# A change to a kernel

A Trainium2 kernel in raw Bass. Each change is traced through the code before it is run; then its result is given, and at the end why.

## The inputs

From the reference program:

~~~python
kernel_name = 'mk_adaln_d1_jaxref_r2_f5b9ad'
~~~

The reference program's inputs, by name, type and shape:

~~~text
L0_attn_x: float32 [2, 4096, 512]
L0_attn_win_f: float32 [2048, 512]
L0_attn_wconv_f: float32 [1024, 1, 4]
L0_attn_bconv_f: float32 [1024]
L0_attn_wx_f: float32 [64, 1024]
L0_attn_wdt_f: float32 [1024, 32]
L0_attn_bdt_f: float32 [1024]
L0_attn_Alog_f: float32 [1024, 16]
L0_attn_Dp_f: float32 [1024]
L0_attn_wout_f: float32 [512, 1024]
L0_attn_win_b: float32 [2048, 512]
L0_attn_wconv_b: float32 [1024, 1, 4]
L0_attn_bconv_b: float32 [1024]
L0_attn_wx_b: float32 [64, 1024]
L0_attn_wdt_b: float32 [1024, 32]
L0_attn_bdt_b: float32 [1024]
L0_attn_Alog_b: float32 [1024, 16]
L0_attn_Dp_b: float32 [1024]
L0_attn_wout_b: float32 [512, 1024]
L0_attn_wproj: float32 [512, 1024]
L0_attn_bproj: float32 [512]
L0_ffn_weight: float32 [512, 512]
L0_ffn_bias: float32 [512]
L0_c: float32 [2, 512]
L0_wmod: float32 [512, 3072]
~~~

## The kernel

This version passes the check below. Parts that the changes do not touch are left out, as marked.

~~~python
import concourse.bass as bass
from concourse import mybir
from contextlib import ExitStack
ACT = mybir.ActivationFunctionType
ALU = mybir.AluOpType
AX = mybir.AxisListType
EXP_LN = "natural_log_exp_and_others"
SILU = "silu_and_others"
f32 = mybir.dt.float32
u32 = mybir.dt.uint32
f8 = mybir.dt.float8e4
P = 128
D = 512
DI = 1024
N = 16
TAPS = 4
RANK = 32
L = 4096
NB = 2
ROWS = NB * L
T = 512
TT = T // P
KD = D // P
MT = DI // P
NQ = N // 2
POS = MT * NQ
CH_DIR = ROWS // T
CHUNKS = 2 * CH_DIR
CH_SEQ = L // T
HALO = TAPS - 1
W_U = T + HALO
BLK = 32
NBLK = D // BLK
FP6_MAX = 7.5
EPS = 1e-5
GRID = 64.0
TURNED = (1, 5, 9)
ASIDE = (3, 4, 7, 11)
LATE = 3
SIDE = tuple(sorted(TURNED + ASIDE))
STRAIGHT = [n for n in range(N) if n not in SIDE]
NS, NA, NT = len(STRAIGHT), len(ASIDE), len(TURNED)
COPIES = ((3, 4), (7,), (11,))
KEPT_WITH = {n: ns[-1] for ns in COPIES for n in ns}
JOINS = {n: min(KEPT_WITH[n] // 2 + LATE, NQ - 1) for n in ASIDE}
HC, HR, HV = 4, 4, 3
TURN = 8
AHEAD = 4
GROUP = 32
NG = P // GROUP
assert MT * NS % HC == 0 and HR == NA and HV == NT
assert all(b - a == ns[1] - ns[0] for ns in (*COPIES, TURNED) for a, b in zip(ns, ns[1:]))
assert sorted(n for ns in COPIES for n in ns) == sorted(ASIDE)
GENERAL = [
    ("D1", (0,), 0), ("Z0", (1, 2), 1), ("O0", (2, 2, 3, 3, 4, 4, 5, 5), 0), ("O1", (6, 6, 7, 7, 9, 9, 10, 10), 0),
# ... lines 56 to 60 left out
    ("U7", (43, 43), 1), ("C6", (45,), 0), ("D7", (47,), 1), ("C7", (48,), 0), ("Z6", (49, 50), 1),
    ("X", (50, 51, 53, 54), 0), ("K", (56,), 1), ("D0", (56,), 0), ("Z7", (58, 59), 0), ("H0", (58,), 1),
    ("H1", (60,), 1), ("H2", (61,), 0), ("H3", (62,), 1),
]
OWN_BANK = 2
PER_TILE = [(f"Y{(j - 1) % MT}", (j * NQ,), OWN_BANK) for j in range(MT)]
PER_TILE += [(f"T{j * N + n}", (j * NQ + n // 2 + 1,), OWN_BANK) for j in range(MT) for n in TURNED]
FIRST = {kind: k for k, kind in enumerate("YDZT")}
SCHEDULE = sorted(GENERAL + PER_TILE, key=lambda entry: (entry[1][0], FIRST.get(entry[0][0], len(FIRST))))
EV = len(SCHEDULE)
AT = {name: at for name, at, bank in SCHEDULE}
BANK = {name: bank for name, at, bank in SCHEDULE}
BY_END = [name for name, at, bank in sorted(SCHEDULE, key=lambda entry: entry[1][-1])]
NUM = {name: e for e, name in enumerate(BY_END)}
LAST = {}
# ... lines 76 to 78 left out
MIDWAY = [f"Z{j}" for j in range(MT)] + [f"T{j * N + TURNED[-1]}" for j in range(MT)]
TAKE = {name: at[-1] + (2 if name[0] in "ZTUCDXK" else 1) for name, at, bank in SCHEDULE}
assert all(TAKE[name] <= POS - 1 for name in TAKE)
BY_ACT = [name for name in sorted(AT, key=lambda name: (TAKE[name], name not in MIDWAY, NUM[name])) if name[0] != "Y"]
EVA = len(BY_ACT)
NUM_ACT = {name: e for e, name in enumerate(BY_ACT)}
GATED = {7: (("Z", 0),), 15: (("Z", 1),), 23: (("Z", 2),), 31: (("C", 0), ("Z", 3)), 39: (("C", 2), ("Z", 4)),
# ... lines 86 to 89 left out
PROLOGUE = (["H0", "H1", "H2", "H3", "U0", "U1", "U2", "C0", "U3", "C1", "U4", "C2", "U5", "C3", "U6", "C4", "U7", "C5",
             "C6", "C7", "X", "K", "D0", "H0'", "H1'", "H2'", "H3'"])
PRO = len(PROLOGUE)
PRO_NUM = {name: e for e, name in enumerate(PROLOGUE)}
assert all(LAST[name][0][0] != "Y" for name in LAST if LAST[name][1])
RING = 2
NORM_POS = 50
C_SCALE, C_SHIFT, C_KEEP, C_KEEP_PREV, C_ROWS = 0, KD, 2 * KD, 2 * KD + 1, 2 * KD + 2
MODC = C_ROWS + 2 * TT
XR, XS = ROWS // P, ROWS // P // 2
def setup_stage(nc, io, dram):
    with ExitStack() as ctx:
        sb = lambda name, shape, dt=f32: ctx.enter_context(nc.sbuf_tensor(name, shape, dt))
        sem = lambda name: ctx.enter_context(nc.semaphore(name))
# ... lines 104 to 119 left out
        pf = ctx.enter_context(nc.psum_tensor("su_pf", [P, CH_DIR, 2 * TT], f32))
        pp = ctx.enter_context(nc.psum_tensor("su_ps", [P, 4, D], f32))
        pm = ctx.enter_context(nc.psum_tensor("su_pm", [P, 3 * KD, NB], f32))
# ... lines 123 to 135 left out
        BY = XR // 8
        def load_rows(engine, k):
            engine.dma_start(xs[:, k * BY % XS:k * BY % XS + BY, :],
                             io["x"][k * BY * P:(k + 1) * BY * P, :].rearrange("(t p) d -> p t d", p=P)).then_inc(x_loaded[k], 16)
# ... lines 140 to 195 left out
        def _(act):
# ... lines 197 to 216 left out
            for a in range(2):
                ins = act.copy(modt[:, CH_DIR:CHUNKS, C_ROWS + a * TT:C_ROWS + (a + 1) * TT], pf[:, ::-1, a * TT:(a + 1) * TT][:, :, ::-1])
            ins.then_inc(table_made, 1)
        @block.tensor
# ... lines 221 to 277 left out
            def read_rows(k):
                dve.wait_ge(x_loaded[k], 16)
                for t in range(BY):
                    ins = nc.vector.bn_stats(row_stats[:, k * BY + t, :], xs[:, (k * BY + t) % XS, :])
                ins.then_inc(rows_read, 1)
            def add_rows(k):
                dve.wait_ge(rows_read, k + 1)
                for t in range(BY):
                    ins = nc.vector.bn_aggr(mv[:, k * BY + t, :], row_stats[:, k * BY + t, :])
                ins.then_inc(rows_made, 1)
# ... lines 288 to 307 left out
def scan_stage(nc, io, dram):
    with ExitStack() as ctx:
        sb = lambda name, shape, dt=f32: ctx.enter_context(nc.sbuf_tensor(name, shape, dt))
        ps = lambda name, shape: ctx.enter_context(nc.psum_tensor(name, shape, f32))
        sem = lambda name: ctx.enter_context(nc.semaphore(name))
# ... lines 313 to 326 left out
        Bb, Cb = sb("Bb", [P, N, T]), sb("Cb", [P, N, T])
        sp_a, sp_r = sb("sp_a", [P, T]), sb("sp_r", [P, T])
        delta, du = sb("delta", [P, 2, T]), sb("du", [P, 2, T])
        dBu = sb("dBu", [P, AHEAD, 2, T])
        hC, hR = sb("hC", [P, HC, T]), sb("hR", [P, HR, T])
        hV, turned = sb("hV", [P, HV, T]), sb("turned", [P, NT, T])
        CT = sb("CT", [P, 2, TT, N])
        yt = sb("yt", [P, T])
        state = sb("state", [P, MT * N])
        scans = ps("scans", [P, 4, T])
        h, dA = scans[:, 0, :], [scans[:, k + 1, :] for k in range(3)]
# ... lines 338 to 354 left out
        dl_exp, dl_ln, delta_made, du_made = sem("dl_exp"), sem("dl_ln"), sem("delta_made"), sem("du_made")
        dA_made, dBu_made, h_made = sem("dA_made"), sem("dBu_made"), sem("h_made")
        hR_made, hR_used, aside_saved, turned_saved = (sem("hR_made"), sem("hR_used"), sem("aside_saved"),
                                                       sem("turned_saved"))
        hC_made, hC_used, state_saved, state_kept = (sem("hC_made"), sem("hC_used"), sem("state_saved"),
                                                     sem("state_kept"))
        yT_taken, gated = sem("yT_taken"), sem("gated")
        gain_loaded, tapped_too = sem("gain_loaded"), sem("tapped_too")
        block = ctx.enter_context(nc.Block())
        H0, C0, U0, R0, S0, A0, V0, K0, Z0, O0, DU0 = 2 * AHEAD, HC, HC, HR, 1, len(COPIES), 1, MT, 1, 16, 1
        ready = lambda i, name: i * EV + (PRO + NUM[name] + 1)
        freed = lambda i, name: i * EVA + (PRO + NUM_ACT[name] + 1)
        straight = lambda g, n: g * NS + (len([k for k in STRAIGHT if k < n]) + C0)
        aside = lambda g, n: g * NA + len([k for k in ASIDE if k < n])
        copied = lambda g, n: g * len(COPIES) + len([ns for ns in COPIES if ns[-1] <= KEPT_WITH[n]])
        KEEPING = [q for q in range(NQ) if 2 * q in STRAIGHT or 2 * q + 1 in STRAIGHT]
        kept = lambda g, q: g * len(KEEPING) + len([k for k in KEEPING if k < q])
        IN_PLACE = [n for n in STRAIGHT if n % 2]
        dA_bank = lambda v, j, n: (n + v * MT + j) % 3
        @block.sync
        def _(sp):
            def load_x(rows, row0):
                for tt in range(TT):
                    sp.dma_start(xin[:, tt, :], io[rows][bass.ds(row0 + tt * P, P), :]).then_inc(x_loaded, 16)
            def load_wu(d, m):
                sp.dma_start(win_u[:, m % RING].rearrange("p k c -> p (k c)"), io["win"][d, m]).then_inc(wu_loaded[m % RING], 16)
            def load_wt(d, m):
                sp.dma_start(wtap[:, m % RING].rearrange("p j c -> p (j c)"),
                             dram["wtap"][d, m]).then_inc(wt_loaded[m % RING], 16)
            def store_pre(par, m):
                sp.dma_start(dram["pre"][par, m][:, HALO:], pre[:, m % 2, :]).then_inc(pre_stored[m % 2], 16)
            def load_tapped(par, m, place=tapped, there=tapped_loaded):
                rows = dram["pre"][par, m].rearrange("(j c) w -> c j w", c=GROUP)
                for k in range(TAPS):
                    sp.dma_start(place[k * GROUP:(k + 1) * GROUP, :, :], rows[:, :, k:k + T]).then_inc(there, 16)
            def store_hist(par):
                sp.dma_start(dram["pre"][par].rearrange("m p w -> p m w")[:, :, 0:HALO], hist[:]).then_inc(hist_stored, 16)
            def load_comb(d, half):
                sp.dma_start(comb[:, half * TT:(half + 1) * TT, :],
                             dram["comb"][d][:, half * TT * D:(half + 1) * TT * D]).then_inc(comb_loaded[half], 16)
            def load_z(d, j):
                sp.dma_start(win_z[:, j % 2].rearrange("p k c -> p (k c)"), io["win"][d, MT + j]).then_inc(wz_loaded[j % 2], 16)
                sp.dma_start(skip[:, j % 2], dram["skip"][d, j]).then_inc(sk_loaded[j % 2], 16)
            def load_steps(d):
                sp.dma_start(wdt[:], io["wdtT"][d]).then_inc(wdt_loaded, 16)
                sp.dma_start(bdt[:], io["bdt"][:, d, :]).then_inc(wdt_loaded, 16)
            def load_BC(s, stored, last, turned, d):
                sp.dma_start(dram["bc"][s], dbc[RANK:RANK + 2 * N, :]).then_inc(dbc_stored, 16)
                sp.wait_ge(dbc_stored, stored)
                for q in range(NQ):
                    if last is not None:
                        sp.wait_ge(dBu_made, last * NQ + q + 1)
                    src = dram["bc"][s][2 * q:2 * q + 2, :].rearrange("n t -> (n t)")
                    sp.dma_start(Bb[:, 2 * q:2 * q + 2, :].rearrange("p n t -> p (n t)"),
                                 src.partition_broadcast(P)).then_inc(B_loaded[q], 16)
                    if last is not None:
                        if 2 * q in ASIDE or 2 * q + 1 in ASIDE:
                            sp.wait_ge(hR_made, aside(last, 2 * q + 2))
                        else:
                            sp.wait_ge(hC_made, straight(last, 2 * q + 2))
                    src = dram["bc"][s][N + 2 * q:N + 2 * q + 2, :].rearrange("n t -> (n t)")
                    sp.dma_start(Cb[:, 2 * q:2 * q + 2, :].rearrange("p n t -> p (n t)"),
                                 src.partition_broadcast(P)).then_inc(C_loaded[q], 16)
                    if q == NQ - 3:
                        sp.wait_ge(bg_ready, turned)
                        load_comb(d, 0)
            def chunk(i, s, rows, row0, d, d1, d2):
                for p in range(POS):
                    j, g = p // NQ, i * MT + p // NQ
                    if p == 0:
                        for m in range(RING):
                            load_wu(d1, m)
                        load_wt(d1, 0)
                    if p == AT["O3"][-1] + 1:
                        sp.wait_ge(bg_ready, ready(i, "O3"))
                        load_x(rows, row0)
                    if p == TAKE["O3"] + 2:
                        sp.wait_ge(bg_free, freed(i, "O3"))
                        sp.dma_start(gain[:], dram["gain"][:, bass.ds(i, 1), :].rearrange("p a c -> p (a c)")).then_inc(gain_loaded, 16)
                    if p == 1:
                        sp.wait_ge(bg_ready, ready(i, "Y7"))
                        load_z(d, 1)
                    if p % NQ == 1 and j > 0:
                        sp.wait_ge(bg_ready, ready(i, f"Y{j - 1}"))
                        load_z(d if j < MT - 1 else d1, (j + 1) % MT)
                    for tt in range(TT):
                        if p == TAKE[f"O{tt}"]:
                            sp.wait_ge(bg_free, freed(i, f"O{tt}"))
                            sp.dma_start(dram["part"][bass.ds(i * KD + tt, 1)].rearrange("a p t -> p (a t)"),
                                         outev[:, tt % 2, :]).then_inc(out_stored[tt % 2], 16)
# ... lines 445 to 503 left out
            for m in range(MT + 1):
# ... lines 505 to 510 left out
                if m == 0:
                    continue
                before = m - 1
                if before >= 2:
# ... lines 515 to 551 left out
            for k in range(RING):
                for loaded in (wu_loaded, wt_loaded):
                    sp.wait_ge(loaded[k], 16 * len(range(k, MT, RING)) * (CHUNKS + 1))
            for k in range(2):
                sp.wait_ge(wz_loaded[k], 64 * CHUNKS + 16 * (1 - k))
# ... lines 557 to 569 left out
        def _(pool):
            pool.memset(ident[:], 0.0).then_inc(consts_made, 1)
            pool.wait_ge(consts_made, 1)
            pool.affine_select(out=ident[:], in_=ident[:], compare_op=ALU.not_equal, fill=1.0, base=0,
                               pattern=[[-1, P]], channel_multiplier=1)
            pool.memset(state[:], 0.0)
            pool.memset(hist[:], 0.0)
            pool.memset(u[:, 1], 0.0)
            pool.memset(turned[:], 0.0)
            pool.memset(dbc[:], 0.0)
            pool.memset(z[:], 0.0).then_inc(consts_made, 1)
            for started, count in ((h_made, H0), (hC_made, C0), (hC_used, U0), (hR_used, R0), (state_saved, S0),
                                   (aside_saved, A0), (turned_saved, V0), (state_kept, K0), (z_made, Z0), (hist_made, 1), (dA_made, DU0)):
                pool.sem_inc(started, count)
            def steps(g, m, s, made):
                pool.wait_ge(dl_ln, g + 1)
                pool.tensor_tensor(delta[:, m % 2, :], sp_a[:], sp_r[:], ALU.add).then_inc(delta_made, 1)
                pool.wait_ge(delta_made, g + 1)
                if m == 0:
                    pool.wait_ge(u_made, made)
                pool.tensor_tensor(du[:, m % 2, :], delta[:, m % 2, :], u[:, s, m, :], ALU.mult).then_inc(du_made, 1)
            steps(0, 0, 0, MT)
            with pool.Fori(0, CHUNKS // TURN) as r:
                for v in range(TURN):
                    i, s = r * TURN + v, v % 2
                    for j in range(MT):
                        g = i * MT + j
                        pool.wait_ge(du_made, g + 1)
                        for q in range(NQ):
                            p = j * NQ + q
                            pool.wait_ge(h_made, g * N + 2 * (q + 1 - AHEAD) + H0)
                            if j == 0:
                                pool.wait_ge(B_loaded[q], i * 16 + 16)
                            pool.tensor_tensor(dBu[:, q % AHEAD], Bb[:, 2 * q:2 * q + 2, :],
                                               du[:, j % 2, :].unsqueeze(1).broadcast_to([P, 2, T]),
                                               ALU.mult).then_inc(dBu_made, 1)
                            for n in ASIDE:
                                if q == JOINS[n]:
                                    k = ASIDE.index(n)
                                    pool.wait_ge(aside_saved, copied(g, n) + A0)
                                    if j == 0:
                                        pool.wait_ge(C_loaded[n // 2], i * 16 + 16)
                                    pool.tensor_tensor(hR[:, k, :], hR[:, k, :], Cb[:, n, :], ALU.mult).then_inc(hR_made, 1)
                            if q == 6:
                                m, ms = (j + 1, s) if j + 1 < MT else (0, 1 - s)
# ... lines 615 to 618 left out
        def _(act):
            def take_step(made, bank, g, m):
                act.wait_ge(bg_ready, made)
                if not isinstance(g, int) or g > 0:
                    act.wait_ge(delta_made, g)
                act.activation(sp_r[:], bank[:], ACT.Relu, bias=bdt[:, m:m + 1])
                act.activation(sp_a[:], bank[:], ACT.Abs, bias=bdt[:, m:m + 1]).then_inc(bg_free, 1)
            def step_exp(taken):
                act.wait_ge(bg_free, taken)
                act.activation(sp_a[:], sp_a[:], ACT.Exp, scale=-1.0).then_inc(dl_exp, 1)
            def step_ln(g):
                act.wait_ge(dl_exp, g + 1)
                act.activation(sp_a[:], sp_a[:], ACT.Ln, bias=1.0).then_inc(dl_ln, 1)
            def take_hT(made, bank, k, slot, table):
                act.wait_ge(bg_ready, made)
                act.activation(hT[:, slot, k, :], bank[:], ACT.Identity, scale=table[:, C_SCALE + k:C_SCALE + k + 1],
                               bias=table[:, C_SHIFT + k:C_SHIFT + k + 1]).then_inc(bg_free, 1)
            def take_u(made, bank, c, m, stored):
                act.wait_ge(bg_ready, made)
                if m < 2 and not isinstance(c, int):
                    act.wait_ge(out_stored[m], c * 32 + O0)
                act.wait_ge(hist_stored, stored)
                if not isinstance(c, int) or m >= 2:
                    act.wait_ge(pre_stored[m % 2], c * 64 + (m // 2) * 16)
                act.mul(hist[:, m, :], bank[:, T - HALO:T], cur[:, C_KEEP:C_KEEP + 1]).then_inc(hist_made, 1)
                act.copy(pre[:, m % 2, :], bank[:]).then_inc(bg_free, 1)
            def take_conv(made, bank, m, s):
                act.wait_ge(bg_ready, made)
                act.activation(u[:, s, m, :], bank[:], ACT.Identity, bias=bconv[:, m:m + 1]).then_inc(bg_free, 1)
            def silu_u(taken, m, count, s):
                act.wait_ge(bg_free, taken)
                both = u[:, s, m:m + count, :].rearrange("p m t -> p (m t)")
                act.activation(both, both, ACT.Silu).then_inc(u_made, count)
            def take_z(made, bank, g):
                act.wait_ge(bg_ready, made)
                act.wait_ge(gated, g + 1)
                act.copy(z[:], bank[:]).then_inc(bg_free, 1)
            def silu_z(taken):
                act.wait_ge(bg_free, taken)
                act.activation(z[:], z[:], ACT.Silu).then_inc(z_made, 1)
            def take_dbc(made, bank):
                act.wait_ge(bg_ready, made)
                act.copy(dbc[0:RANK + 2 * N, :], bank[0:RANK + 2 * N, :]).then_inc(bg_free, 1)
            def take_CT(made, bank, slot):
                act.wait_ge(bg_ready, made)
                rows = bank[:].rearrange("p (t n) -> p t n", t=TT)
                act.copy(CT[:, slot], rows[:, :, RANK + N:RANK + 2 * N]).then_inc(bg_free, 1)
            def take_turned(made, bank, n, s):
                act.wait_ge(bg_ready, made)
                for tt in range(TT):
                    ins = act.mul(turned[:, TURNED.index(n), tt * P:(tt + 1) * P], bank[:, tt * P:(tt + 1) * P],
                                  CT[:, s, tt, n:n + 1])
                ins.then_inc(bg_free, 1)
            def take_out(made, bank, c, tt, stored):
                act.wait_ge(bg_ready, made)
                act.wait_ge(out_stored[tt % 2], stored)
                if tt < 2:
                    act.wait_ge(pre_stored[tt], c * 64 + 64)
                act.activation(outev[:, tt % 2, :], bank[:], ACT.Identity, scale=gain[:, tt:tt + 1],
                               bias=gain[:, KD + tt:KD + tt + 1]).then_inc(bg_free, 1)
            def take_yT(g, last_read):
                act.wait_ge(hC_used, straight(g + 1, 0))
                act.wait_ge(bg_ready, last_read)
                act.copy(yt[:], yT[:]).then_inc(yT_taken, 1)
            def normalize(c, tt, table):
                if tt == 0:
                    act.wait_ge(x_loaded, c * (16 * TT) + 16 * TT)
                act.activation(xin[:, tt, :], xin[:, tt, :], ACT.Identity, scale=table[:, C_ROWS + tt:C_ROWS + tt + 1],
                               bias=table[:, C_ROWS + TT + tt:C_ROWS + TT + tt + 1]).then_inc(ln_done, 1)
            def step_dA(g, j, v, n):
                if n >= 3:
                    act.wait_ge(h_made, g * N + (n - 3) + 1 + H0)
                else:
                    before = [k for k in (N - 3, N - 2, N - 1)
                              if dA_bank(*((v, j - 1) if j else ((v - 1) % TURN, MT - 1)), k) == dA_bank(v, j, n)][0]
                    if before in IN_PLACE:
                        act.wait_ge(hC_made, straight(g - 1, before + 1))
                    else:
                        act.wait_ge(h_made, g * N - N + before + 1 + H0)
                act.activation(dA[dA_bank(v, j, n)][:], delta[:, j % 2, :], ACT.Exp,
                               scale=A[:, v % 2, j * N + n:j * N + n + 1]).then_inc(dA_made, 1)
            nc.scalar.preload_act_table_set(EXP_LN)
            act.wait_ge(consts_made, 2)
            act.wait_ge(cleared, 1)
            act.wait_ge(modt_loaded, 16)
            for tt in range(TT):
                normalize(0, tt, modt[:, 0, :])
            act.wait_ge(cur_loaded, 16)
            act.wait_ge(bconv_loaded, 16)
            for e, name in enumerate(PROLOGUE):
                bank, k = bg[e % 2], int(name[1:2] or 0)
                if name[0] == "H" and e < KD:
                    take_hT(e + 1, bank, k, 0, modt[:, 0, :])
                elif name[0] == "H":
                    take_hT(e + 1, bank, k, 1, modt[:, 1, :])
                elif name[0] == "U":
                    take_u(e + 1, bank, 0, k, 32)
                elif name[0] == "C":
                    take_conv(e + 1, bank, k, 0)
                    if k == MT - 1:
                        nc.scalar.preload_act_table_set(SILU)
                        silu_u(e + 1, 0, MT, 0)
                        nc.scalar.preload_act_table_set(EXP_LN)
                elif name == "X":
                    take_dbc(e + 1, bank)
                elif name == "K":
                    take_CT(e + 1, bank, 0)
                else:
                    act.wait_ge(wdt_loaded, 32)
                    take_step(e + 1, bank, 0, 0)
                    step_exp(e + 1)
                    step_ln(0)
                    for tt in range(TT):
                        normalize(1, tt, modt[:, 1, :])
            act.wait_ge(bg_free, PRO)
            with act.Fori(0, CHUNKS // TURN) as r:
                for v in range(TURN):
                    i, s = r * TURN + v, v % 2
                    bank = lambda name: bg[BANK[name]]
                    act.wait_ge(bg_free, freed(i - 1, "K"))
                    act.wait_ge(A_loaded[s], r * (8 * TURN) + (v // 2 * 16 + 16))
                    for j in range(MT):
                        g = i * MT + j
                        m, ms = (j + 1, s) if j + 1 < MT else (0, 1 - s)
                        act.wait_ge(delta_made, g + 1)
                        for q in range(NQ):
                            p = j * NQ + q
                            step_dA(g, j, v, 2 * q)
                            if q == 1:
                                take_yT(g - 1, ready(i - 1, "Y6") if j == 0 else ready(i, f"Y{(j - 2) % MT}"))
                            if p == TAKE[f"D{m}"] + 1:
                                step_exp(freed(i, f"D{m}"))
                            if p == TAKE[f"D{m}"] + 2:
                                step_ln(g + 1)
                            for name in BY_ACT:
                                if p == TAKE[name] and name == f"Z{j}":
                                    take_z(ready(i, name), bank(name), g)
                                elif p == TAKE[name] and name in MIDWAY:
                                    take_turned(ready(i, name), bank(name), TURNED[-1], s)
                            step_dA(g, j, v, 2 * q + 1)
                            if q == 5:
                                last = (j - 1) % MT
                                act.wait_ge(state_saved, kept(g, 0) + S0)
                                act.wait_ge(aside_saved, g * len(COPIES) + A0)
                                act.wait_ge(turned_saved, g + V0)
                                act.mul(state[:, last * N:(last + 1) * N], state[:, last * N:(last + 1) * N],
                                        cur[:, C_KEEP_PREV:C_KEEP_PREV + 1]).then_inc(state_kept, 1)
                            if p == 12:
                                act.wait_ge(cur_loaded, i * 16 + 32)
                            for name in BY_ACT:
                                kind, k = name[0], int(name[1:] or 0)
                                if p != TAKE[name] or name in MIDWAY:
                                    continue
                                if kind == "D":
                                    if k == 0:
                                        act.wait_ge(wdt_loaded, i * 32 + 64)
                                    take_step(ready(i, name), bank(name), g + 1, k)
                                if kind == "O":
                                    if k == 0:
                                        act.wait_ge(gain_loaded, i * 16 + 16)
                                    take_out(ready(i, name), bank(name), i, k, i * 32 + (k // 2) * 16 + O0)
                                if kind == "U":
                                    take_u(ready(i, name), bank(name), i + 1, k, i * 16 + 48)
                                if kind == "C":
                                    if k == 0:
                                        act.wait_ge(bconv_loaded, i * 16 + 32)
                                    take_conv(ready(i, name), bank(name), k, 1 - s)
                                if kind == "X":
                                    act.wait_ge(dbc_stored, i * 16 + 16)
                                    take_dbc(ready(i, name), bank(name))
                                if kind == "T":
                                    take_turned(ready(i, name), bank(name), k % N, s)
                                if kind == "K":
# ... lines 792 to 810 left out
        def _(pe):
            def bank_free(i, name):
                before, earlier = LAST[name]
                c = i - 1 if earlier else i
                if before[0] == "Y":
                    pe.wait_ge(gated, c * MT + (int(before[1:]) + 2 if before != "Y7" else 1))
                else:
                    pe.wait_ge(bg_free, freed(c, before))
            def bank_free_before(e):
                if e >= 2:
                    pe.wait_ge(bg_free, e - 1)
            def transpose_x(bank, k, c):
                pe.wait_ge(ln_done, c * TT + TT)
                for tt in range(TT):
                    ins = nc.tensor.matmul(bank[:, tt * P:(tt + 1) * P], xin[:, tt, k * P:(k + 1) * P], ident[:],
                                           start=True, stop=True, is_transpose=True, skip_group_check=True)
                ins.then_inc(bg_ready, 1)
            def project_u(bank, c, m, slot, ks):
                per = len(range(m % RING, MT, RING))
                pe.wait_ge(wu_loaded[m % RING], (c * per + m // RING + 1) * 16)
                if m == 0 and not isinstance(c, int):
                    pe.wait_ge(bg_free, freed(c - 2, "H3"))
                for k in ks:
                    ins = nc.tensor.matmul(bank[:], win_u[:, m % RING, k, :], hT[:, slot, k, :],
                                           start=(k == 0), stop=(k == KD - 1))
                if ks[-1] == KD - 1:
                    ins.then_inc(bg_ready, 1)
            def convolve(bank, c, m):
                per = len(range(m % RING, MT, RING))
                pe.wait_ge(wt_loaded[m % RING], (c * per + m // RING + 1) * 16)
                place = tapped
# ... lines 842 to 850 left out
            def project_z(bank, j, slot, loads, ks):
                pe.wait_ge(wz_loaded[j % 2], loads)
                for k in ks:
                    ins = nc.tensor.matmul(bank[:], win_z[:, j % 2, k, :], hT[:, slot, k, :],
                                           start=(k == 0), stop=(k == KD - 1))
                if ks[-1] == KD - 1:
                    ins.then_inc(bg_ready, 1)
            def project_dbc(bank, c, s, ms):
                pe.wait_ge(wx_loaded, c * 16 + 16)
                pe.wait_ge(u_made, c * MT + ms[-1] + 1)
                for m in ms:
                    ins = nc.tensor.matmul(bank[0:RANK + 2 * N, :], wx[:, m, :], u[:, s, m, :],
                                           start=(m == 0), stop=(m == MT - 1))
                if ms[-1] == MT - 1:
                    ins.then_inc(bg_ready, 1)
            def transpose_C(bank):
                for tt in range(TT):
                    ins = nc.tensor.matmul(bank[:, tt * P:(tt + 1) * P], dbc[:, tt * P:(tt + 1) * P], ident[:],
                                           start=True, stop=True, is_transpose=True, skip_group_check=True)
                ins.then_inc(bg_ready, 1)
            def transpose_state(bank, g, j, n):
                pe.wait_ge(h_made, g * N + n + 1 + H0)
                for tt in range(TT):
                    ins = nc.tensor.matmul(bank[:, tt * P:(tt + 1) * P], hV[:, TURNED.index(n), tt * P:(tt + 1) * P],
                                           ident[:], start=True, stop=True, is_transpose=True, skip_group_check=True)
                ins.then_inc(bg_ready, 1)
            def project_step(bank, m):
                nc.tensor.matmul(bank[:], wdt[:, m * P:(m + 1) * P], dbc[0:RANK, :],
                                 start=True, stop=True).then_inc(bg_ready, 1)
            def project_out(bank, c, tt, s, ks):
                for k in ks:
                    m = (k + TT) % MT
                    if tt == 0 and k % TT == 0:
                        pe.wait_ge(comb_loaded[m // TT], c * 16 + 16)
                    if tt == 0 and k == 0:
                        pe.wait_ge(gated, c * MT + 1)
                    ins = nc.tensor.matmul(bank[:], comb[:, m, tt * P:(tt + 1) * P], u[:, s, m, :],
                                           start=(k == 0), stop=(k == MT - 1))
                if ks[-1] == MT - 1:
                    ins.then_inc(bg_ready, 1)
            def add_state(product, first):
                for tt in range(TT):
                    ins = nc.tensor.matmul(yT[:, tt * P:(tt + 1) * P], product[:, tt * P:(tt + 1) * P], ident[:],
                                           start=first and tt == 0, stop=False, is_transpose=True, skip_group_check=True)
                return ins
# ... lines 896 to 909 left out
            def background(i, s, p):
                for name, at, own in SCHEDULE:
                    bank, kind, k = bg[own], name[0], int(name[1:] or 0)
                    for piece in range(len(at)):
                        if at[piece] != p:
                            continue
                        part = lambda count: range(count // len(at) * piece, count // len(at) * (piece + 1))
                        if piece == 0:
                            bank_free(i, name)
                        if kind == "Y":
                            j, sk = k, (i * 64 if k < MT - 1 else i * 64 - 64) + (k // 2) * 16 + 16
                            turn_back(bank, i * MT + p // NQ - 1, k, s if k < MT - 1 else 1 - s, sk + 16 * (k % 2),
                                      freed(i if k < MT - 1 else i - 1, f"T{k * N + TURNED[-1]}"))
                        if kind == "T":
                            transpose_state(bank, i * MT + p // NQ, k // N, k % N)
# ... lines 925 to 966 left out
            with pe.Fori(0, CHUNKS // TURN) as r:
                for v in range(TURN):
                    i, s = r * TURN + v, v % 2
                    for j in range(MT):
                        g = i * MT + j
                        for q in range(NQ):
                            background(i, s, j * NQ + q)
                            if q == 0:
                                pe.wait_ge(yT_taken, g + 1)
                            for n in ASIDE:
                                if q == JOINS[n]:
                                    pe.wait_ge(hR_made, aside(g, n + 1))
                                    add_state(hR[:, ASIDE.index(n), :], False).then_inc(hR_used, 1)
                            for n in (2 * q, 2 * q + 1):
                                if n in STRAIGHT:
                                    pe.wait_ge(hC_made, straight(g, n + 1))
                                    add_state(hC[:, (j * NS + STRAIGHT.index(n)) % HC, :], n == 0).then_inc(hC_used, 1)
            pe.wait_ge(bg_free, EVA * CHUNKS + PRO)
            turn_back(bg[OWN_BANK], MT * CHUNKS - 1, MT - 1, 1, 64 * CHUNKS + 16, EVA * CHUNKS + PRO)
# ... lines 986 to 990 left out
        def _(dve):
            def gate(made, bank, g, m, s):
                dve.wait_ge(bg_ready, made)
                dve.wait_ge(z_made, g + 1 + Z0)
                nc.vector.tensor_tensor(u[:, s, m, :], bank[:], z[:], ALU.mult).then_inc(gated, 1)
            def h_free(g, n):
                before = [k for k in STRAIGHT if k < n and k not in IN_PLACE]
                dve.wait_ge(hC_made, straight(g, before[-1] + 1) if before
                            else straight(g - 1, [k for k in STRAIGHT if k not in IN_PLACE][-1] + 1))
            nc.vector.memset(yT[:], 0.0).then_inc(cleared, 1)
            dve.wait_ge(consts_made, 2)
            with dve.Fori(0, CHUNKS // TURN) as r:
                for v in range(TURN):
                    i, s = r * TURN + v, v % 2
                    for j in range(MT):
                        g = i * MT + j
                        dve.wait_ge(state_kept, g - 6 + K0)
                        for q in range(NQ):
# ... lines 1009 to 1011 left out
                            for k in range(2):
                                n = 2 * q + k
                                c = j * N + n
                                dve.wait_ge(dA_made, g * N + n + 1 + DU0)
                                if n in ASIDE:
                                    dve.wait_ge(hR_used, aside(g, n) + 1)
                                    to = hR[:, ASIDE.index(n), :]
                                elif n in TURNED:
                                    dve.wait_ge(bg_ready, ready(i if j else i - 1, f"T{((j - 1) % MT) * N + n}"))
                                    dve.wait_ge(turned_saved, g + V0)
                                    to = hV[:, TURNED.index(n), :]
                                elif n in IN_PLACE:
                                    to = dA[dA_bank(v, j, n)][:]
                                else:
                                    h_free(g, n)
                                    to = h[:]
                                nc.vector.tensor_tensor_scan(to, dA[dA_bank(v, j, n)][:], dBu[:, q % AHEAD, k, :],
                                                             state[:, c:c + 1], ALU.mult, ALU.add).then_inc(h_made, 1)
                            if q == 1:
                                name = f"Y{(j - 1) % MT}"
                                gate(ready(i, name), bg[OWN_BANK], g - 1, (j - 1) % MT, s if j else 1 - s)
                            pair = (2 * q, 2 * q + 1)
                            own = [n for n in pair if n in STRAIGHT]
                            for n in own:
                                c = j * N + n
                                dve.wait_ge(h_made, g * N + n + 1 + H0)
                                bank = dA[dA_bank(v, j, n)] if n in IN_PLACE else h
                                if len(own) == 1:
                                    nc.vector.tensor_copy(state[:, c:c + 1], bank[:, T - 1:T]).then_inc(state_saved, 1)
                                dve.wait_ge(hC_used, straight(g, n) - C0 + 1)
                                if j == 0 and n == own[0]:
                                    dve.wait_ge(C_loaded[q], i * 16 + 16)
                                nc.vector.tensor_tensor(hC[:, (j * NS + STRAIGHT.index(n)) % HC, :], bank[:],
                                                        Cb[:, n, :], ALU.mult).then_inc(hC_made, 1)
                                if n == pair[0]:
                                    dve.wait_ge(h_made, g * N + n + 2 + H0)
                                if n == pair[0] and len(own) == 2:
                                    if dA_bank(v, j, n + 1) == 0:
                                        nc.vector.tensor_copy(state[:, c:c + 2], scans[:, 0:2, T - 1]).then_inc(state_saved, 1)
                                    else:
                                        nc.vector.tensor_copy(state[:, c:c + 1], h[:, T - 1:T])
                                        nc.vector.tensor_copy(state[:, c + 1:c + 2],
                                                              dA[dA_bank(v, j, n + 1)][:, T - 1:T]).then_inc(state_saved, 1)
                            for n in pair:
                                for ns, places, saved in [(ns, hR, aside_saved) for ns in COPIES] + [(TURNED, hV, turned_saved)]:
                                    if n != ns[-1]:
                                        continue
                                    dve.wait_ge(h_made, g * N + n + 1 + H0)
                                    k = (ASIDE if places is hR else TURNED).index(ns[0])
                                    step = ns[1] - ns[0] if len(ns) > 1 else 1
                                    nc.vector.tensor_copy(state[:, j * N + ns[0]:j * N + n + 1:step],
                                                          places[:, k:k + len(ns), T - 1]).then_inc(saved, 1)
            gate(EV * CHUNKS + PRO + 1, bg[OWN_BANK], MT * CHUNKS - 1, MT - 1, 1)
def final_stage(nc, io, dram, out):
    PAIRS = ROWS // (2 * P)
    HALF = PAIRS // NB
    SLOTS = 4
    with ExitStack() as ctx:
        sb = lambda name, shape, dt=f32: ctx.enter_context(nc.sbuf_tensor(name, shape, dt))
        ps = lambda name, shape: ctx.enter_context(nc.psum_tensor(name, shape, f32))
        sem = lambda name: ctx.enter_context(nc.semaphore(name))
        ident = sb("f_ident", [P, P])
        cT, cB = sb("f_cT", [P, KD, NB]), sb("f_cB", [P, NB, KD, P])
        wmod, row = sb("f_wmod", [P, KD, 3 * D]), sb("f_row", [P, D])
        SC, SH, GB, GBB = range(4)
        tab, tmp = sb("f_tab", [P, NB, 4, D]), sb("f_tmp", [P, 2, D])
        wq, wT = sb("f_wq", [P, KD, D]), sb("f_wT", [P, NB, KD, D])
        xr, pf, pb = (sb("f_x", [P, SLOTS, 2, D]), sb("f_pf", [P, SLOTS, KD, 2 * P]), sb("f_pb", [P, SLOTS, KD, 2 * P]))
        turned = sb("f_turned", [P, 2, KD, 2 * P])
        x1, nrm = sb("f_x1", [P, SLOTS, 2, D]), sb("f_nrm", [P, 2, 2, D])
        stats, mv = sb("f_st", [P, 2, 6]), sb("f_mv", [P, 2, 2])
        rstd, minus_rstd, nb = sb("f_rstd", [P, 2]), sb("f_minus_rstd", [P, 2]), sb("f_nb", [P, 2])
        scale = sb("f_scale", [P, 2, 4 * NBLK])
        ratio, grid = sb("f_ratio", [P, 4 * D]), sb("f_grid", [P, 4 * D], f8)
        xd, xdT = sb("f_xd", [P, 2, 2, D]), sb("f_xdT", [P, 2, KD, P])
        res = sb("f_res", [P, 2, 2, D])
        eps, below, pad = sb("f_eps", [P, 1]), sb("f_below", [P, 1]), sb("f_pad", [P, 1])
        spare, act_spare = sb("f_spare", [P, 1]), sb("f_act_spare", [P, 1])
        pt, po, both = ps("f_pt", [P, 2, D]), ps("f_po", [P, 2, D]), ps("f_both", [P, 2, D])
        per = ps("f_per", [P, 3, 4 * NBLK])
        amax, own, rscale = per[:, 0, :], per[:, 1, :], per[:, 2, :]
        consts_made, small, wmod_loaded, w_in = sem("f_consts"), sem("f_small"), sem("f_wmodl"), sem("f_win")
        silu_made, cB_made, mod_mm, mod_taken = sem("f_silu"), sem("f_cB_made"), sem("f_mod_mm"), sem("f_mod_taken")
        dstep, tab_made, wq_made = sem("f_dstep"), sem("f_tab_made"), sem("f_wq_made")
# ... lines 1096 to 1099 left out
        bn_made, stats_made, log_made, rstd_made = sem("f_bn"), sem("f_stats"), sem("f_log"), sem("f_rstd_made")
        negated, nb_made, nrm_made, scaled, h_made = (sem("f_negated"), sem("f_nb_made"), sem("f_nrm_made"),
                                                      sem("f_scaled"), sem("f_h_made"))
        amax_made, scale_made, rscale_made, ratio_made = (sem("f_amax_made"), sem("f_scale_made"), sem("f_rscale_made"),
# ... lines 1104 to 1108 left out
        block = ctx.enter_context(nc.Block())
        def over_pairs(engine, step):
            for lo, hi in ((4, HALF - 4), (HALF, PAIRS - 4)):
                for r in range(lo - 4, lo):
                    step(r, r % 4, None)
                with engine.Fori(0, (hi - lo) // 4) as q:
                    for a in range(4):
                        step(q * 4 + (lo + a), a, lo // HALF)
            for r in range(PAIRS - 4, PAIRS):
                step(r, r % 4, None)
        batch_of = lambda r, batch: batch if batch is not None else r // HALF
        exists = lambda r: not isinstance(r, int) or 0 <= r < PAIRS
        loads_to = lambda r, a: r * 12 + (48 - 12 * (a % SLOTS))
# ... lines 1122 to 1124 left out
        def wait_past(engine, semaphore, value):
            if not isinstance(value, int) or value > 0:
                engine.wait_ge(semaphore, value)
# ... lines 1128 to 1133 left out
            def share(direction, g):
                first = (1 + direction * CH_DIR + g // 2) * KD
                cols = slice(g % 2 * 2 * P, (g % 2 + 1) * 2 * P)
                return dram["part"][first:first + KD, :, cols].rearrange("k p t -> p k t")
            def load(r):
                wait_past(sp, x1_made, r - SLOTS + 1)
                s = r % SLOTS
                sp.dma_start(pf[:, s], share(0, r)).then_inc(loaded[s], 16)
                sp.dma_start(pb[:, s], share(1, PAIRS - 1 - r)).then_inc(loaded[s], 16)
                sp.dma_start(xr[:, s], tiles(io["x"][r * (2 * P):(r + 1) * (2 * P), :])).then_inc(loaded[s], 16)
            def store(r):
                sp.wait_ge(res_made, 2 * r + 2)
                sp.dma_start(tiles(out[r * (2 * P):(r + 1) * (2 * P), :]), res[:, r % 2]).then_inc(stored[r % 2], 16)
# ... lines 1147 to 1159 left out
        def _(pool):
# ... lines 1161 to 1168 left out
            def modulate(r, a, b):
                pool.wait_ge(nrm_made, r + 1)
                pool.tensor_tensor(nrm[:, a % 2], nrm[:, a % 2], by_row(b, SC), ALU.mult).then_inc(scaled, 1)
                pool.wait_ge(scaled, r + 1)
                pool.tensor_tensor(nrm[:, a % 2], nrm[:, a % 2], by_row(b, SH), ALU.add).then_inc(h_made, 1)
            def add_bias(r, a, b):
                pool.wait_ge(nrm_made, r + 1)
                x = x1[:, a % SLOTS]
                pool.tensor_tensor(x, x, by_row(b, GBB), ALU.add).then_inc(bias_added, 1)
            def step(r, a, batch):
                pool.wait_ge(grid_made, r + 1)
                wait_past(pool, xdT_mm, 2 * r - 2)
                pool.tensor_tensor(spare[:], eps[:], eps[:], ALU.add)
                pool.tensor_tensor(blocks(xd[:, a % 2].rearrange("p t n -> p (t n)")), blocks(grid[:, 0:2 * D]),
                                   per_block(scale[:, a % 2, 0:2 * NBLK], 2 * NBLK), ALU.mult).then_inc(xd_made, 1)
                if exists(r + 1):
                    add_bias(r + 1, a + 1, batch_of(r + 1, batch))
                if exists(r + 2):
                    modulate(r + 2, a + 2, batch_of(r + 2, batch))
# ... lines 1188 to 1190 left out
            pool.wait_ge(tab_made, 2)
            over_pairs(pool, step)
        @block.scalar
        def _(act):
# ... lines 1195 to 1197 left out
            for b in range(NB):
                ins = act.copy(cB[:, b], cT[:, :, b].unsqueeze(2).broadcast_to([P, KD, P]))
            ins.then_inc(cB_made, 1)
            nc.scalar.preload_act_table_set(EXP_LN)
            act.wait_ge(consts_made, 2)
            act.wait_ge(w_ratio, 1)
            act.copy(act_spare[:], eps[:])
            act.activation(grid[:], ratio[:], ACT.Identity, bias=below[:, 0:1], saturate=False).then_inc(w_grid, 1)
            def normalize(r, a):
# ... lines 1207 to 1223 left out
            def turn(r, a):
                s = a % SLOTS
                act.wait_ge(loaded[s], loads_to(r, a))
                wait_past(act, both_made, r - 1)
                act.copy(turned[:, a % 2], pb[:, s, :, ::-1]).then_inc(turned_made, 1)
            def step(r, a, batch):
                if exists(r + 3):
                    turn(r + 3, a + 3)
# ... lines 1232 to 1234 left out
                wait_past(act, xd_made, r)
                act.copy(act_spare[:], eps[:])
                act.activation(grid[:, 0:2 * D], ratio[:, 0:2 * D], ACT.Identity, bias=below[:, 0:1], saturate=False).then_inc(grid_made, 1)
                if exists(r + 2):
                    normalize(r + 2, a + 2)
                for t in range(2):
                    act.wait_ge(xdT_mm, 2 * r + (t + 1))
                    wait_past(act, ffn_mm, 2 * r - 1 + t)
                    act.copy(xdT[:, t].rearrange("p k c -> p (k c)"), pt[:, t, :]).then_inc(xdT_made, 1)
            for r in range(3):
                turn(r, r)
            normalize(0, 0)
            normalize(1, 1)
            over_pairs(act, step)
        @block.tensor
        def _(pe):
# ... lines 1251 to 1286 left out
            pe.wait_ge(wT_made, KD)
            def step(r, a, batch):
                b = batch_of(r, batch)
                if exists(r + 3):
# ... lines 1291 to 1305 left out
            add_shares(2, 2)
            over_pairs(pe, step)
        @block.vector
        def _(dve):
            steps_done = [0]
            def then_wait(ins):
                steps_done[0] += 1
                ins.then_inc(dstep, 1)
                dve.wait_ge(dstep, steps_done[0])
# ... lines 1315 to 1371 left out
            def finish(r, a, stores):
                dve.wait_ge(bias_added, r + 1)
                wait_past(dve, stored[a % 2], stores)
                for t in range(2):
                    dve.wait_ge(ffn_mm, 2 * r + (t + 1))
                    nc.vector.tensor_tensor(res[:, a % 2, t], po[:, t], x1[:, a % SLOTS, t], ALU.add).then_inc(res_made, 1)
            def divide(r, a):
                src, n = nrm[:, a % 2].rearrange("p t n -> p (t n)"), 2 * NBLK
                dve.wait_ge(h_made, r + 1)
                wait_past(dve, scale_made, r)
                nc.vector.tensor_reduce(amax[:, 0:n], blocks(src), AX.X, ALU.max,
# ... lines 1383 to 1393 left out
                nc.vector.tensor_tensor(blocks(ratio[:, 0:2 * D]), blocks(src), per_block(rscale[:, 0:n], n),
                                        ALU.mult).then_inc(ratio_made, 1)
            def step(r, a, batch):
                divide(r, a)
                if exists(r + 2):
                    residual(r + 2, a + 2)
                if exists(r - 1):
                    finish(r - 1, a + 3, stores_to(r - 3, a - 3))
            over_pairs(dve, step)
            finish(PAIRS - 1, PAIRS - 1, stores_to(PAIRS - 3, PAIRS - 1))
def program(nc, io, out):
    dram = {
        "comb": nc.dram_tensor("comb_scratch", (2, P, MT * D), f32).ap(),
        "wtap": nc.dram_tensor("wtap_scratch", (2, MT, P, NG * GROUP), f32).ap(),
        "pre": nc.dram_tensor("pre_scratch", (2, MT, P, W_U), f32).ap(),
        "skip": nc.dram_tensor("skip_scratch", (2, MT, P, P), f32).ap(),
        "modt": nc.dram_tensor("mod_scratch", (P, CHUNKS + 2, MODC), f32).ap(),
        "gain": nc.dram_tensor("gain_scratch", (P, CHUNKS, 2 * KD), f32).ap(),
        "A": nc.dram_tensor("A_scratch", (P, 2, MT * N), f32).ap(),
        "bc": nc.dram_tensor("bc_scratch", (2, 2 * N, T), f32).ap(),
        "part": nc.dram_tensor("part_scratch", ((CHUNKS + 1) * KD, P, T), f32).ap(),
# ... lines 1415 to 1418 left out
def kernel(**inputs):
# ... lines 1420 to 1448 left out
    for name, v in layouts.items():
        arrays[f"in_{name}"] = np.ascontiguousarray(v)
        io[name] = nc.dram_tensor(f"in_{name}", v.shape, mybir.dt.from_np(v.dtype), kind="ExternalInput").ap()
    out = nc.dram_tensor("out_rows", (ROWS, D), f32, kind="ExternalOutput").ap()
# ... lines 1453 to 1456 left out
~~~

## The check

Each version is built for the chip and then run in the instruction-level simulator with its race detector on. The run must end, and the outputs must be finite and agree with the reference within bounds. A version can fail by a data race, a semaphore race, a deadlock, NaN or inf, wrong values, a read of memory that it has not written, or a refusal by the build. The simulator fills memory that was never written with NaN and refuses most reads of bytes that still belong to an earlier tile.

## Change 1, to the kernel above

~~~diff
--- before.py
+++ after.py
@@ -697,6 +697,15 @@
                         act.wait_ge(h_made, g * N - N + before + 1 + H0)
                 act.activation(dA[dA_bank(v, j, n)][:], delta[:, j % 2, :], ACT.Exp,
                                scale=A[:, v % 2, j * N + n:j * N + n + 1]).then_inc(dA_made, 1)
+            def keep_states(g, j, n):
+                for ns, places, saved in [(ns, hR, aside_saved) for ns in COPIES] + [(TURNED, hV, turned_saved)]:
+                    if n != ns[-1] + 3:
+                        continue
+                    act.wait_ge(h_made, g * N + ns[-1] + 1 + H0)
+                    k = (ASIDE if places is hR else TURNED).index(ns[0])
+                    step = ns[1] - ns[0] if len(ns) > 1 else 1
+                    act.copy(state[:, j * N + ns[0]:j * N + ns[-1] + 1:step],
+                             places[:, k:k + len(ns), T - 1]).then_inc(saved, 1)
             nc.scalar.preload_act_table_set(EXP_LN)
             act.wait_ge(consts_made, 2)
             act.wait_ge(cleared, 1)
@@ -744,6 +753,7 @@
                         for q in range(NQ):
                             p = j * NQ + q
                             step_dA(g, j, v, 2 * q)
+                            keep_states(g, j, 2 * q)
                             if q == 1:
                                 take_yT(g - 1, ready(i - 1, "Y6") if j == 0 else ready(i, f"Y{(j - 2) % MT}"))
                             if p == TAKE[f"D{m}"] + 1:
@@ -756,6 +766,7 @@
                                 elif p == TAKE[name] and name in MIDWAY:
                                     take_turned(ready(i, name), bank(name), TURNED[-1], s)
                             step_dA(g, j, v, 2 * q + 1)
+                            keep_states(g, j, 2 * q + 1)
                             if q == 5:
                                 last = (j - 1) % MT
                                 act.wait_ge(state_saved, kept(g, 0) + S0)
@@ -1052,15 +1063,6 @@
                                         nc.vector.tensor_copy(state[:, c:c + 1], h[:, T - 1:T])
                                         nc.vector.tensor_copy(state[:, c + 1:c + 2],
                                                               dA[dA_bank(v, j, n + 1)][:, T - 1:T]).then_inc(state_saved, 1)
-                            for n in pair:
-                                for ns, places, saved in [(ns, hR, aside_saved) for ns in COPIES] + [(TURNED, hV, turned_saved)]:
-                                    if n != ns[-1]:
-                                        continue
-                                    dve.wait_ge(h_made, g * N + n + 1 + H0)
-                                    k = (ASIDE if places is hR else TURNED).index(ns[0])
-                                    step = ns[1] - ns[0] if len(ns) > 1 else 1
-                                    nc.vector.tensor_copy(state[:, j * N + ns[0]:j * N + n + 1:step],
-                                                          places[:, k:k + len(ns), T - 1]).then_inc(saved, 1)
             gate(EV * CHUNKS + PRO + 1, bg[OWN_BANK], MT * CHUNKS - 1, MT - 1, 1)
 def final_stage(nc, io, dram, out):
     PAIRS = ROWS // (2 * P)
~~~

### Trace

1. The diff by hunk.
 - Hunk 1 adds `keep_states(g, j, n)` in the scalar block. It waits on `h_made`, reads `hR` or `hV` column T-1, writes `state` columns, and increments `aside_saved` or `turned_saved`.
 - Hunk 2 calls it after `step_dA(g, j, v, 2 * q)`.
 - Hunk 3 calls it after `step_dA(g, j, v, 2 * q + 1)`.
 - Hunk 4 removes the same copies, with their `h_made` wait, from the vector block.

2. When the copies fire. The condition is `n != ns[-1] + 3: continue`. The group (3,4) fires at n=7, (7,) at n=10, (11,) at n=14, and TURNED (1,5,9) at n=12. All are at most 15, so each group g makes three `aside_saved` increments and one `turned_saved` increment, as before. The order 7, 10, 14 matches `copied(g, n)`: 3g+1, 3g+2, 3g+3. No copy spills past the last group, g=127.

3. Operands. For (3,4): `state[:, j*16+3 : j*16+5 : 1]` is [P,2] and `hR[:, 0:2, T-1]` is [P,2]. For (7,) and (11,) both sides are [P,1], with k=2 and 3. For TURNED: `state[:, j*16+1 : j*16+10 : 4]` names columns 1, 5, 9 and `hV[:, 0:3, 511]` is [P,3]. All are fp32 SBUF tensors starting at partition 0, and ScalarE reads and writes SBUF. Copy is a filler function present in every activation set, so EXP_LN stays usable. `hR`, `hV` and `state` are the names from the enclosing stage; their sources were written by the scans.

4. Does each copy see finished scans? The wait is `g * N + ns[-1] + 1 + H0`. At g=0 with H0=8: copy (3,4) waits 13, copy 7 waits 16, copy 9 waits 18, copy 11 waits 20. The fifth scan (n=4) brings `h_made` to 13, and scan 3 precedes it. At g=5 the first is 80+13=93. The preceding `step_dA` at n=7 waits `g*N + 4 + 1 + H0`, the same number, and n=10, 12, 14 match likewise. So the new waits never hold ACT longer than it was already held.

5. Does a copy overwrite a `state` column that a scan still reads? Scan n of group g reads `state[:, c:c+1]` as its initial value. The copy of that column waits for the `h_made` increment of that scan, which is attached to the scan and so fires on its completion. The write follows the read.

6. Does the next chunk's scan see the new value, and the scaled one? ACT at q=5 of group g scales `last = (j-1) % MT` after waiting `aside_saved >= 3g + 3` and `turned_saved >= g + 1`. Those counts are the start values 3 and 1 plus all copies of groups 0..g-1, which now come from ACT itself. In group g, copies at n=7 and n=10 have been issued by then, but they only raise the count later in ACT's order; reaching 3g+3 still means group g-1 is complete. They touch columns of j, while the mul touches those of j-1. DVE then waits `state_kept >= g - 6 + K0` with K0=8; group g-7 raises it to g-6+8, and its `last` is j. At g=8, j=0: the increment is that of g=1, whose `last` is 0, after the copies of g=0. This self-wait also covers the ACT-to-ACT read after write, so pipelining does no harm.

7. Can `hR` be changed before ACT has read it? Pool multiplies `hR` in place after `aside_saved >= copied(g, n) + A0`. For n=3 and 4 at q=5 that is 3g+4, which the copy at ACT n=7 supplies; n=7 at q=6 needs 3g+5; n=11 at q=7 needs 3g+6. The scan is ordered before the pool multiply through `h_made`, the ACT copy and `aside_saved`. DVE rewrites `hR` after `hR_used >= 4g + idx + 1` with R0=4, the add of group g-1, which waits on `hR_made`. The chain includes the ACT copy.

8. `hV`: DVE's scan waits `turned_saved >= g + V0` before writing. At g=1 this is 2, the ACT copy of g=0. The PE reader is covered by the `bg_ready` wait in the same branch.

9. Could a semaphore wait be met by the wrong increment? `aside_saved` and `turned_saved` receive pool's `sem_inc` and then ACT's. The first ACT copy requires `h_made` 13, hence five scans and `dBu` from pool. Pool produces `dBu` after its `sem_inc` loop, so the start counts are ordered first. After the change DVE increments neither.

10. Does any cycle appear? Pool at q=5 issues `dBu` for q=5, then waits for ACT at n=7, q=3. ACT there needs only scan 4 and its earlier takes. Pool q=6 needs ACT n=10, which is the first step of q=5. Pool q=7 needs ACT n=14, first in q=7; before it, ACT's q=6 takes wait for PE background at q=5 or earlier, since TAKE is at least one position after the last piece. PE reaches background q=5 before its `hR` join at q=5. Scan 11 needs `dBu` of q=5, issued before pool's wait there. DVE at n=1 of g+1 needs ACT n=12 of g, which needs scan 9 of g only. `take_yT` at q=1 of g+1 needs PE's q=7 join of g, hence the copy at n=14 of g, already earlier on ACT. Most of `background` is left out, but SCHEDULE's positions support this. No loop is seen.

11. What did the removed waits protect on DVE? They were `h_made` for n=4, 7, 9, 11. Pairs (6,7), (8,9) and (10,11) still wait `g*N + n + 2 + H0` with n = `pair[0]`, the same count. Only pair (4,5) loses a wait. Next is scan 6 into `h`, guarded by `h_free` (`hC_made` of n=2), and the n=6 product waits for its own `h_made`. Nothing on DVE reads scan 4's output any more.

12. Simultaneous writes to `state`. While ACT writes columns 1, 5, 9, DVE may write column 8 from `h`, and later 10. While ACT copies 3, 4, DVE may write 6. Are these overlaps? The strided access names only 1, 5, 9, and the columns are distinct 4-byte words. The claim would fail only if ranges were compared by their hull. `hR` behaves alike: scan 7 may write slot 2 while ACT reads slots 0 and 1. No PSUM access is added.

13. Weighing. Every producer and consumer of the moved copies has a counted wait with unchanged totals. The riskiest new access is ACT's strided write to `state` beside DVE's scans and copies; it closes with `act.wait_ge(h_made, g * N + ns[-1] + 1 + H0)` before and `state_kept` after. Remaining doubt lies in the left-out lines. The forecast is a pass.

Verdict before the run: it passes the check (chance of passing: 88 in 100).

### Result

The version failed with a data race.

~~~text
RaceCondition: Single-core race (core 0)
WRITE(Cb) without proper synchronization with prior op READ(Cb) which is DVE instruction #431, but this WRITE is only synchronized with DVE instructions through #429. The current op is SDMA packets on HWDGE queue of SP (qSPDynamicHW) engines 0,1,2,3,4,5,6,7,8,9,10,11,12,13,14,15 (#234 on engine 0).
Prior Instruction I-33415 : DVE TensorTensor wait:S[hC_used]>=R[DVE_tmp_33412] out=[dt.float32@hC_set+512:[[2048, 128], [1, 512]]] in=[dt.float32@scans_set:[[2048, 128], [1, 512]], dt.float32@Cb_set+3072:[[8192, 128], [1, 512]]] op=AluOpType.mult  update:S[hC_made]++1
Current Instruction I-1058 :  SP DMACopy wait:S[hR_made]>=R[SP_tmp_1055] out=[dt.float32@Cb_set+3072:[[8192, 128], [1, 1024]]] in=[dt.float32@bc_scratch_set+27648:[[0, 128], [1, 1024]]] queue=qSPDynamicHW mode=Copy oob_is_err=True cce_op=AluOpType.bypass single_packet=False ant_dge_precooked=True  update:S[C_loaded3]+=16
~~~

## Trying a fix

The message names SP's load of `Cb` pair q=3 (offset 3072, `C_loaded3`), which waits only on `hR_made`, racing DVE's read of `Cb[:, 6, :]` for `hC`. That read is issued after scans 6 and 7. Before the change DVE then copied state 7 and raised `aside_saved`, so the pool product and its `hR_made` followed the n=6 product. Now `keep_states` raises it on ACT after `act.wait_ge(h_made, g * N + ns[-1] + 1 + H0)`, which counts scan 7 only. Pair (10, 11) at q=5 has the same gap; at q=1 scan 4 follows product 2, and q=2 has no straight product. The load must also wait for `hC_made`. Putting that in `load_BC` mends both pairs, keeps the copies on ACT and adds no wait there.

~~~diff
--- before.py
+++ after.py
@@ -411,6 +411,5 @@
                         if 2 * q in ASIDE or 2 * q + 1 in ASIDE:
                             sp.wait_ge(hR_made, aside(last, 2 * q + 2))
-                        else:
-                            sp.wait_ge(hC_made, straight(last, 2 * q + 2))
+                        sp.wait_ge(hC_made, straight(last, 2 * q + 2))
                     src = dram["bc"][s][N + 2 * q:N + 2 * q + 2, :].rearrange("n t -> (n t)")
                     sp.dma_start(Cb[:, 2 * q:2 * q + 2, :].rearrange("p n t -> p (n t)"),
~~~

`straight(last, 8)` counts the n=6 product and `straight(last, 12)` the n=10 product, so both reads precede their loads, while `hR_made` still covers the pool reads. The loads at q=4 and q=6 already wait for higher `hC_made` counts, so the new waits ask for nothing new from the group and a deadlock is unlikely. The remaining risk is another ordering that ran through the old DVE copies, in the left-out lines; none shows in the printed ones. Chance of passing: 87 in 100.

The patched version passed the check.

The pass confirms that the race is gone and shows no second fault; the patched version was not run on a chip. The patch cures the fault: each C load now waits for the DVE products of its pair. At q=1 and q=2 the added waits give no new order, since `hR_made` already implied product 2. The copies stay on ACT. The q=5 wait was not tested apart from the q=3 one.

## Why change 1 failed

The rule is that a write over a buffer must be ordered after every earlier read of it. The Trainium skill, "Trainium Architecture — The Big Picture", states that engines synchronise only through semaphores, so a chip could deliver the next chunk's C to a delayed product. Before the change, the place of DVE's copy of n=7 in its queue, behind the n=6 product, made `hR_made` stand for both readers; the copy of n=11 did so for n=10.

The trace in hindsight. Step 7 followed `aside_saved` to `hR_made` but checked only the reuse of `hR`: "The chain includes the ACT copy". It never asked who else waits on `hR_made`. No step visited `load_BC`, which is printed and relies on that semaphore to free `Cb`.

Step 11 asked only what the removed waits protected on DVE: "Nothing on DVE reads scan 4's output any more". The removed increments also told others that earlier DVE products were complete.

Listing the readers at q=3 in `load_BC` (n=6 by DVE, n=7 by pool) and walking back from `hR_made` would have ended at scan 7, ahead of the n=6 product. Step 13's "Every producer and consumer of the moved copies has a counted wait" was therefore too narrow: unchanged counts do not preserve what a count implies.

Step 2's "the last group, g=127" is false: CHUNKS is 32 and MT is 8, so there are 256 groups and the last is g=255. The slip does not bear on the race.

To carry over. When a semaphore's increment moves from one engine to another, list every wait reached through it, including waits further down the chain, and check which earlier instructions of the old engine each one relied on to be finished.
